# A change to a kernel

A Trainium2 kernel in raw Bass. Each change is traced through the code before it is run; then its result is given, and at the end why.

## The inputs

From the reference program:

~~~python
kernel_name = 'mk_conv_attn_hybrid_d4_conv_nchw512_r4_17d616'
~~~

The reference program's inputs, by name, type and shape:

~~~text
x: float32 [8, 128, 16, 16]
L0_conv_Wb: float32 [16, 128]
L0_conv_Wc: float32 [16, 128]
L0_conv_Wd: float32 [128, 128]
L0_conv_gamma: float32 [1]
L1_conv_W_qkv: float32 [384, 128]
L1_conv_b_qkv: float32 [384]
L1_conv_W_proj: float32 [128, 128]
L1_conv_b_proj: float32 [128]
L2_ffn_Wg: float32 [128, 8]
L2_ffn_W1: float32 [8, 128, 512]
L2_ffn_b1: float32 [8, 512]
L2_ffn_W2: float32 [8, 512, 128]
L2_ffn_b2: float32 [8, 128]
L3_attn_rope_cos: float32 [512, 16]
L3_attn_rope_sin: float32 [512, 16]
L3_attn_W_q: float32 [128, 128]
L3_attn_W_k: float32 [128, 128]
L3_attn_W_v: float32 [128, 128]
L3_attn_W_o: float32 [128, 128]
L3_attn_q_norm_w: float32 [16]
L3_attn_k_norm_w: float32 [16]
L3_ffn_router: float32 [128, 8]
L3_ffn_shared_gate: float32 [128, 64]
L3_ffn_shared_up: float32 [128, 64]
L3_ffn_shared_down: float32 [64, 128]
L3_ffn_W_gate: float32 [8, 128, 64]
L3_ffn_W_up: float32 [8, 128, 64]
L3_ffn_W_down: float32 [8, 64, 128]
~~~

## The kernel

This version passes the check below. Parts that the changes do not touch are left out, as marked.

~~~python
from contextlib import ExitStack
import concourse.bass as bass
from concourse import mybir
from concourse.alu_op_type import AluOpType as ALU
F32 = mybir.dt.float32
BF16 = mybir.dt.bfloat16
I32 = mybir.dt.int32
U32 = mybir.dt.uint32
ACT = mybir.ActivationFunctionType
AX = mybir.AxisListType
P = 128
IMAGES = 8
N = 256
# ... lines 14 to 20 left out
SLOTS = 4
# ... lines 22 to 25 left out
WIN = 32
KEYS = WIN + P
NO_KEY = -1.0e30
class Signal:
    def __init__(self, sem, per, ahead):
        self.sem, self.per, self.ahead = sem, per, per if ahead else 0
    def after(self, turn, count=None):
        return turn * self.per + self.ahead + (self.per if count is None else count)
    def before(self, turn):
        return turn * self.per + self.ahead
class Chain:
    def __init__(self, eng, sem, idle=None):
        self.eng, self.sem, self.idle, self.count, self.base = eng, sem, idle, 0, 0
    def turn(self, i, steps):
        self.base, self.count = i * steps, 0
    def __call__(self, ins):
        ins.then_inc(self.sem, 1)
        self.count += 1
        self.eng.wait_ge(self.sem, self.base + self.count)
        if self.idle is not None:
            self.eng.sem_inc(self.idle, 1)
    def ended(self, steps):
        assert self.count == steps, f"a turn has {self.count} linked steps, not {steps}"
def kernel_body(nc, A, out):
    with ExitStack() as ctx:
# ... lines 51 to 54 left out
        def signal(name, per, ahead=False):
            return Signal(sem(name), per, ahead)
        bank = [ctx.enter_context(nc.psum_tensor(f"bank{k}", [P, 512], F32)) for k in range(8)]
# ... lines 58 to 107 left out
        E_s = sb("E_s", [P, SLOTS, NT, N])
        ET_s = sb("ET_s", [P, SLOTS, 2, N])
# ... lines 110 to 134 left out
        def rsqrt(on, link, a, n, fused=True):
# ... lines 136 to 167 left out
        with nc.Block() as block:
            @block.sync
            def _(sp):
# ... lines 171 to 193 left out
                for h in range(HEADS):
                    sp.dma_start(Wo3[32 * (h % SLOTS):32 * (h % SLOTS) + HD, h // SLOTS, :],
# ... lines 196 to 281 left out
        s_ET, s_ETs, s_O = signal("l0_ET", 2), signal("l0_ET_stored", 2), signal("l0_O", 2)
# ... lines 283 to 285 left out
        with nc.Block() as block:
# ... lines 287 to 292 left out
            def _(pe):
                pe.sem_inc(ps_d.sem, ps_d.ahead)
                with pe.Fori(0, GROUPS) as i:
# ... lines 296 to 314 left out
                    for b in range(PAIR):
# ... lines 316 to 320 left out
                        ins.then_inc(s_ET.sem, 1)
                    pe.wait_ge(a_st.sem, a_st.after(i, 4))
                    for b in range(PAIR):
                        pe.wait_ge(s_ETs.sem, s_ETs.after(i, b + 1))
                        for t in range(NT):
                            for kt in range(NT):
                                ins = nc.tensor.matmul(bank[b][:, t * P:(t + 1) * P],
                                                       ET_s[:, b, kt, t * P:(t + 1) * P], v_s[:, b * NT + kt, :],
# ... lines 329 to 338 left out
            def _(act):
                with act.Fori(0, GROUPS) as i:
                    act.wait_ge(ps_x.sem, ps_x.after(i))
                    act.wait_ge(s_done.sem, s_done.before(i))
                    nc.scalar.copy(xT_s[:, :], bank[0][:, :]).then_inc(a_st.sem, 1)
                    act.wait_ge(ps_q.sem, ps_q.after(i, 1))
                    nc.scalar.copy(q_s[:, :], bank[1][0:16, :]).then_inc(a_st.sem, 1)
                    act.wait_ge(ps_q.sem, ps_q.after(i, 2))
                    nc.scalar.copy(k_s[:, :], bank[2][0:16, :]).then_inc(a_st.sem, 1)
                    act.wait_ge(ps_d.sem, ps_d.after(i))
                    nc.scalar.copy(v_s[:, :, :].rearrange("p t c -> p (t c)"), bank[3][:, :]).then_inc(a_st.sem, 1)
# ... lines 350 to 356 left out
            def _(dve):
# ... lines 358 to 360 left out
                with dve.Fori(0, GROUPS) as i:
# ... lines 362 to 366 left out
                    for b in range(PAIR):
                        dve.wait_ge(s_ET.sem, s_ET.after(i, b + 1))
                        nc.vector.tensor_copy(ET_s[:, b, :, :].rearrange("p k n -> p (k n)"), bank[6 + b][:, :]).then_inc(s_ETs.sem, 1)
# ... lines 370 to 420 left out
        def read_stack(sp, image, b, done):
# ... lines 422 to 425 left out
            for n, count in ((0, 3), (3, 3), (6, 2)):
                sp.dma_start(stack[n * HD:(n + count) * HD, b, 1, :, :].rearrange("p h n -> p (h n)"),
                             rows[1][0:count * HD, :]).then_inc(done.sem, 16)
        xs_in = [signal(f"l1_xs_in{b}", 16) for b in range(2)]
        p_q, p_v, a_qk, v_st = signal("l1_qk", 2 * 2), signal("l1_v", 2, True), signal("l1_qk_stored", 2, True), signal("l1_v_stored", 2, True)
        s_c1, s_r1, s_c2, s_c3 = (signal("l1_part1", 2), signal("l1_rest1", 2), signal("l1_part2", 2),
                                  signal("l1_part3", 2, True))
        s_out = [signal(f"l1_parts_in_dram{b}", 6 * 16, True) for b in range(2)]
        s_vpad = sem("v_pads_set")
        qk_in = [signal(f"l1_stack_in{b}", STACK_DMAS * 16) for b in range(PAIR)]
        with nc.Block() as block:
            @block.sync
            def _(sp):
                for b in range(2):
                    sp.sem_inc(s_out[b].sem, s_out[b].ahead)
                for i in range(GROUPS // 2):
                    for b in range(2):
                        sp.wait_ge(p_v.sem, p_v.after(i, b - 1))
                        sp.dma_start(xs2[:, b, :], XN_C[:, bass.ds((i * 2 + b) * W, W)]).then_inc(xs_in[b].sem, 16)
                    if i == 1:
                        sp.wait_ge(s_out[0].sem, s_out[0].after(0))
                        read_stack(sp, bass.ds(0, 1), 0, qk_in[0])
                    for b in range(2):
                        sp.wait_ge(s_c1.sem, s_c1.after(i, b + 1))
                        write_parts(sp, parts, i * 2 + b, b, 0, s_out[b])
                        sp.wait_ge(s_c2.sem, s_c2.after(i, b + 1))
                        write_parts(sp, parts, i * 2 + b, b, 1, s_out[b])
                        sp.wait_ge(s_c3.sem, s_c3.after(i, b + 1))
                        write_parts(sp, parts, i * 2 + b, b, 2, s_out[b])
                for b in range(2):
                    sp.wait_ge(s_out[b].sem, s_out[b].after(GROUPS // 2 - 1))
            @block.tensor
            def _(pe):
                pe.sem_inc(p_v.sem, p_v.ahead)
                with pe.Fori(0, GROUPS // 2) as i:
                    for b in range(2):
                        pe.wait_ge(xs_in[b].sem, xs_in[b].after(i))
                        pe.wait_ge(a_qk.sem, a_qk.after(i, b - 1))
                        for kind in range(2):
                            nc.tensor.matmul(bank[3 * b + kind][:, :], Wqk1[:, kind, :], xs2[:, b, :],
                                             start=True, stop=True).then_inc(p_q.sem, 1)
                        pe.wait_ge(v_st.sem, v_st.after(i, b - 1))
                        for t in range(TILES):
                            ins = nc.tensor.matmul(bank[3 * b + 2][:, t * P:(t + 1) * P], xs2[:, b, t * P:(t + 1) * P],
                                                   WvT[:, :], start=True, stop=True)
                        ins.then_inc(p_v.sem, 1)
            @block.scalar
            def _(act):
                act.sem_inc(a_qk.sem, a_qk.ahead)
                with act.Fori(0, GROUPS // 2) as i:
                    for b in range(2):
                        act.wait_ge(s_c3.sem, s_c3.after(i, b - 1))
                        for kind in range(2):
                            act.wait_ge(p_q.sem, p_q.after(i, 2 * b + kind + 1))
                            ins = nc.scalar.activation(qk_f[:, b, kind, :], bank[3 * b + kind][:, :], ACT.Identity,
                                                       bias=bqk[:, kind:kind + 1], scale=HD ** -0.5 if kind == 0 else 1.0)
                        ins.then_inc(a_qk.sem, 1)
                        act.wait_ge(s_out[b].sem, s_out[b].before(i))
                        act.wait_ge(a_qk.sem, a_qk.after(i, b + 1))
                        nc.scalar.copy(parts[:, b, 0, :, :], qk_f[:, b, :, :]).then_inc(s_c1.sem, 1)
                    for b in range(2):
                        act.wait_ge(s_r1.sem, s_r1.after(i, b + 1))
                        nc.scalar.copy(parts[:, b, 1, :, :], qk_f[:, b, :, :]).then_inc(s_c2.sem, 1)
            @block.vector
            def _(dve):
                dve.sem_inc(s_c3.sem, s_c3.ahead)
                dve.sem_inc(v_st.sem, v_st.ahead)
                with dve.Fori(0, GROUPS // 2) as i:
                    for b in range(2):
                        dve.wait_ge(p_v.sem, p_v.after(i, b + 1))
                        nc.vector.tensor_tensor(vall[:, bass.ds((i * 2 + b) * W, W)].rearrange("p (t c) -> p t c", c=P),
                                                bank[3 * b + 2][:, :].rearrange("p (t c) -> p t c", c=P),
                                                bv_all[:, None, :].broadcast_to([P, TILES, P]), ALU.add).then_inc(v_st.sem, 1)
                        dve.wait_ge(s_c1.sem, s_c1.after(i, b + 1))
                        nc.vector.tensor_tensor(qk_f[:, b, :, :], qk_f[:, b, :, :], parts[:, b, 0, :, :], ALU.subtract).then_inc(s_r1.sem, 1)
                    for b in range(2):
                        dve.wait_ge(s_c2.sem, s_c2.after(i, b + 1))
                        nc.vector.tensor_tensor(parts[:, b, 2, :, :], qk_f[:, b, :, :], parts[:, b, 1, :, :], ALU.subtract).then_inc(s_c3.sem, 1)
            @block.gpsimd
            def _(pool):
                nc.gpsimd.memset(v_pad[:, :, :, :, :], 0.0).then_inc(s_vpad, 1)
                pool.wait_ge(s_vpad, 1)
# ... lines 508 to 513 stand in the diff
        def all_turns(eng, steps):
            for s in range(UNITS):
                steps(0, s, True)
            with eng.Fori(1, GROUPS) as i:
                for s in range(UNITS):
                    steps(i, s, True)
            for s in range(HEADS + KEEP + 1):
                steps(GROUPS, s, False)
# ... lines 522 to 534 stand in the diff
            with nc.Block() as block:
                @block.sync
                def _(sp):
                    read_stack(sp, bass.ds(1, 1), 1, qk_in[1])
                    with sp.Fori(1, GROUPS) as i:
                        for b in range(PAIR):
                            sp.wait_ge(s_S.sem, s_S.after(i, (b - 1) * HEADS))
                            read_stack(sp, bass.ds(i * PAIR + b, 1), b, qk_in[b])
                @block.tensor
                def _(pe):
                    pe.sem_inc(s_S.sem, s_S.ahead)
                    pe.sem_inc(s_PV.sem, s_PV.ahead)
                    def scores(i, u):
                        b, h, j = u // HEADS % PAIR, u % HEADS, u % SLOTS
                        if h == 0:
                            pe.wait_ge(qk_in[b].sem, qk_in[b].after(i))
                        if exists(i, u - SLOTS):
                            pe.wait_ge(s_E.sem, s_E.after(i, u - SLOTS + 1))
                        q, k = stack[:, b, 0, h, :], stack[:, b, 1, h, :]
                        if windowed:
                            nc.tensor.matmul(bank[j][:, 0:2 * KEYS], identb[:, :], bandb[:, :, :].rearrange("p t s -> p (t s)"),
                                             start=True, stop=False, skip_group_check=True)
                            nc.tensor.matmul(bank[j][:, WIN:KEYS], q[:, 0:P], k[:, 0:P],
                                             start=False, stop=False, skip_group_check=True)
                            nc.tensor.matmul(bank[j][:, KEYS:2 * KEYS], q[:, P:N], k[:, P - WIN:N],
                                             start=False, stop=True, skip_group_check=True).then_inc(s_S.sem, 1)
                        else:
                            for t in range(NT):
                                ins = nc.tensor.matmul(bank[j][:, t * N:(t + 1) * N], q[:, t * P:(t + 1) * P], k,
                                                       start=True, stop=True)
                            ins.then_inc(s_S.sem, 1)
# ... lines 566 to 572 stand in the diff
                                                          Ew[:, u % SLOTS, a:a + P], ident[:, :])
                        else:
                            for t in range(NT):
                                for kt in range(NT):
                                    ins = nc.tensor.transpose(bank[4 + u % 2][:, kt * N + t * P:kt * N + (t + 1) * P],
                                                              E_s[:, u % SLOTS, t, kt * P:(kt + 1) * P], ident[:, :])
# ... lines 579 to 585 stand in the diff
                                pe.wait_ge(s_o.sem, s_o.after(i, image))
                        rows, at = slice(32 * (h % SLOTS), 32 * (h % SLOTS) + 32), h // SLOTS * N
                        if windowed:
                            for t in range(NT):
                                nc.tensor.matmul(bank[6][rows, at + t * P:at + (t + 1) * P], v_pad[:, b, t, h, :],
                                                 ET_s[:, u % SLOTS, 0, t * P:(t + 1) * P], start=True, stop=(t == 0),
                                                 skip_group_check=True)
                            nc.tensor.matmul(bank[6][rows, at + P:at + N], v_pad[P - WIN:P, b, 0, h, :],
                                             ET_s[P - WIN:P, u % SLOTS, 1, 0:P], start=False, stop=True,
                                             skip_group_check=True).then_inc(s_PV.sem, 1)
                        else:
                            for kt in range(NT):
                                ins = nc.tensor.matmul(bank[6][rows, at:at + N], v_pad[:, b, kt, h, :],
                                                       ET_s[:, u % SLOTS, kt, :], start=(kt == 0), stop=(kt == NT - 1))
                            ins.then_inc(s_PV.sem, 1)
                    def steps(i, s, new):
                        r, image = s % HEADS, s // HEADS - 1
                        if new:
                            scores(i, s)
                        if exists(i, s - ET_LAG) and (new or s < ET_LAG):
                            turn_exp(i, s - ET_LAG)
                        if exists(i, s - PV_LAG) and (new or s < PV_LAG):
                            values(i, s - PV_LAG)
                        if r == SPREAD and exists(i, image) and (new or image < 0):
                            pe.wait_ge(s_rx.sem, s_rx.after(i, image + 1))
                            if exists(i, image - 1):
                                pe.wait_ge(s_done.sem, s_done.after(i, image))
                            for half in range(2):
                                for t in range(NT):
                                    ins = nc.tensor.transpose(bank[7][:, half * N + t * P:half * N + (t + 1) * P],
                                                              rx[:, t, half, :], ident[:, :])
                            ins.then_inc(s_rT.sem, 1)
                        if r == PROJECT and exists(i, image - 1):
                            pe.wait_ge(s_oT.sem, s_oT.after(i, image))
                            for t in range(NT):
                                for half in range(2):
                                    ins = nc.tensor.matmul(bank[7][:, t * P:(t + 1) * P], oT[:, half, t * P:(t + 1) * P],
                                                           Wp[:, half, :], start=(half == 0), stop=(half == 1))
                            ins.then_inc(s_y.sem, 1)
                        if r == TURN and exists(i, image - 1):
                            pe.wait_ge(s_xn.sem, s_xn.after(i, image))
                            for t in range(NT):
                                a = (image - 1) % PAIR * N + t * P
                                ins = nc.tensor.transpose(bank[7][:, N + t * P:N + (t + 1) * P], xn_s[:, a:a + P], ident[:, :])
                            ins.then_inc(s_xT.sem, 1)
                    all_turns(pe, steps)
                @block.scalar
                def _(act):
                    def steps(i, s, new):
                        r, image = s % HEADS, s // HEADS - 1
                        if r == NORMALISE and exists(i, image - 1):
                            b = (image - 1) % PAIR
                            act.wait_ge(s_rs.sem, s_rs.after(i, image))
                            for t in range(b * NT, (b + 1) * NT):
                                ins = nc.scalar.activation(xn_s[:, t * P:(t + 1) * P], r_s[:, t * P:(t + 1) * P], ACT.Identity,
                                                           bias=shift[:, t:t + 1], scale=rstd[:, t:t + 1])
                            ins.then_inc(s_xn.sem, 1)
                        if r == KEEP and exists(i, image - 1):
                            act.wait_ge(s_xT.sem, s_xT.after(i, image))
                            hold(act)
                            nc.scalar.copy(XN_C[:, bass.ds(i * W + (image - 1) * N, N)], bank[7][:, N:2 * N]).then_inc(s_done.sem, 1)
                        if r == STORE and exists(i, image) and (new or image < 0):
                            if exists(i, image - 1):
                                act.wait_ge(s_oT.sem, s_oT.after(i, image))
                            act.wait_ge(s_PV.sem, s_PV.after(i, (image + 1) * HEADS))
                            nc.scalar.copy(o_raw[:, :, :].rearrange("p f n -> p (f n)"), bank[6][:, :]).then_inc(s_o.sem, 1)
                        if new:
                            act.wait_ge(s_nm.sem, s_nm.after(i, s + 1))
                            if exists(i, s - SLOTS):
                                act.wait_ge(s_ET.sem, s_ET.after(i, s - SLOTS + 1))
                            for t in range(NT):
                                if windowed:
                                    to, of = (Ew[:, s % SLOTS, 0:P], bank[s % SLOTS][:, WIN:KEYS]) if t == 0 else (
                                        Ew[:, s % SLOTS, P:P + KEYS], bank[s % SLOTS][:, KEYS:2 * KEYS])
                                else:
                                    to, of = E_s[:, s % SLOTS, t, :], bank[s % SLOTS][:, t * N:(t + 1) * N]
                                ins = nc.scalar.activation(to, of,
# ... lines 663 to 668 stand in the diff
                    link = Chain(dve, s_link)
                    STEPS = 3
                    def steps(i, s, new):
                        r, image = s % HEADS, s // HEADS - 1
                        if new:
                            dve.wait_ge(s_S.sem, s_S.after(i, s + 1))
                            nc.vector.tensor_reduce(negmax[:, s // HEADS, s % HEADS, :],
# ... lines 676 to 682 stand in the diff
                            nc.vector.tensor_copy(ET_s[:, u % SLOTS, :, :].rearrange("p k n -> p (k n)")[:, 0:turned],
                                                  bank[4 + u % 2][:, 0:turned]).then_inc(s_ETs.sem, 1)
                        if r == STORE and exists(i, image) and (new or image < 0):
                            if exists(i, image - 1):
                                dve.wait_ge(s_rx.sem, s_rx.after(i, image))
                            dve.wait_ge(s_E.sem, s_E.after(i, (image + 1) * HEADS))
                            nc.vector.reciprocal(rinv[:, image % PAIR, :, :], rowsum[:, image % PAIR, :, :]).then_inc(s_ri.sem, 1)
                        if r == SCALE and exists(i, image) and (new or image < 0):
                            dve.wait_ge(s_rT.sem, s_rT.after(i, image + 1))
                            dve.wait_ge(s_o.sem, s_o.after(i, image + 1))
                            nc.vector.tensor_tensor(oT[:, :, :].rearrange("p f n -> p (f n)"), o_raw[:, :, :].rearrange("p f n -> p (f n)"),
                                                    bank[7][:, :], ALU.mult).then_inc(s_oT.sem, 1)
                        if r == ADD and exists(i, image - 1):
                            image -= 1
                            b = image % PAIR
                            link.turn(i * PAIR + image, STEPS)
                            dve.wait_ge(s_kept.sem, s_kept.after(i, image - 1))
                            dve.wait_ge(s_y.sem, s_y.after(i, image + 1))
                            link(nc.vector.tensor_tensor(r_s[:, b * N:(b + 1) * N], bank[7][:, 0:N],
                                                         R[:, bass.ds(i * W + image * N, N)], ALU.add))
                            for t in range(b * NT, (b + 1) * NT):
                                ins = nc.vector.bn_stats(stats[:, t, :], r_s[:, t * P:(t + 1) * P])
                            link(ins)
                            hold(dve)
                            for t in range(b * NT, (b + 1) * NT):
                                ins = nc.vector.bn_aggr(mv[:, t, :], stats[:, t, :])
                            link(ins)
                            dve.sem_inc(s_mv.sem, 1)
                            link.ended(STEPS)
                    all_turns(dve, steps)
                @block.gpsimd
                def _(pool):
                    link = Chain(pool, s_link_p, idle)
                    def pad(i, b):
                        pool.wait_ge(s_PV.sem, s_PV.after(i, (b - 1) * HEADS))
                        hold(pool)
                        nc.gpsimd.tensor_copy(v_pad[:, b, :, :, 0:HD],
                                              vall[:, bass.ds(i * W + b * N, N)].rearrange("p (t h d) -> p t h d", t=NT, d=HD)).then_inc(s_v.sem, 1)
                    def spread(i, image):
                        if exists(i, image - 1):
                            pool.wait_ge(s_rT.sem, s_rT.after(i, image))
                        pool.wait_ge(s_ri.sem, s_ri.after(i, image + 1))
                        hold(pool)
                        nc.gpsimd.tensor_copy(rx[:, :, :, :].rearrange("p t f (j r) -> p t (f j) r", r=32),
                                              rinv[:, image % PAIR, :, :].rearrange("p h t -> p t h")[:, :, :, None].broadcast_to([P, NT, HEADS, 32])
                                              ).then_inc(s_rx.sem, 1)
                    def rsqrt_image(i, image):
                        a = image % PAIR * NT
                        link.turn(i * PAIR + image, RSQRT_POOL + 2)
                        pool.wait_ge(s_mv.sem, s_mv.after(i, image + 1))
                        hold(pool)
                        link(nc.gpsimd.tensor_scalar(var[:, a:a + NT], mv[:, a:a + NT, 1], 1e-5, None, ALU.add))
                        rsqrt(nc.gpsimd, link, a, NT, fused=False)
                        link(nc.gpsimd.tensor_tensor(shift[:, a:a + NT], mv[:, a:a + NT, 0], rstd[:, a:a + NT], ALU.mult))
                        nc.gpsimd.tensor_scalar(shift[:, a:a + NT], shift[:, a:a + NT], -1.0, None, ALU.mult).then_inc(s_rs.sem, 1)
                        link.ended(RSQRT_POOL + 2)
                    def keep(i, image):
                        b = image % PAIR
                        pool.wait_ge(s_xn.sem, s_xn.after(i, image + 1))
                        hold(pool)
                        if not windowed:
                            nc.gpsimd.tensor_copy(XN_T[:, bass.ds(i * W + image * N, N)], xn_s[:, b * N:(b + 1) * N])
                        nc.gpsimd.tensor_copy(R[:, bass.ds(i * W + image * N, N)], r_s[:, b * N:(b + 1) * N]).then_inc(s_kept.sem, 1)
                    pool.sem_inc(s_kept.sem, s_kept.ahead)
                    def turn(i):
                        pad(i, 0)
                        if exists(i, -2):
                            rsqrt_image(i, -2)
                        if exists(i, -1):
                            spread(i, -1)
                        if exists(i, -2):
                            keep(i, -2)
                        pad(i, 1)
                        if exists(i, -1):
                            rsqrt_image(i, -1)
                        spread(i, 0)
                        if exists(i, -1):
                            keep(i, -1)
                    turn(0)
                    with pool.Fori(1, GROUPS) as i:
# ... lines 763 to 778 left out
        s_ET, s_ETs, s_O = signal("l2_ET", 2), signal("l2_ET_stored", 2), signal("l2_O", 2)
# ... lines 780 to 783 left out
        with nc.Block() as block:
# ... lines 785 to 790 left out
            def _(pe):
                pe.sem_inc(s_S.sem, s_S.ahead)
                with pe.Fori(0, GROUPS) as i:
# ... lines 794 to 801 left out
                    for b in range(PAIR):
# ... lines 803 to 807 left out
                        ins.then_inc(s_ET.sem, 1)
                    for b in range(PAIR):
                        pe.wait_ge(s_ETs.sem, s_ETs.after(i, b + 1))
                        for t in range(NT):
                            for kt in range(NT):
                                ins = nc.tensor.matmul(bank[4 + b][:, t * P:(t + 1) * P], ET_s[:, b, kt, t * P:(t + 1) * P],
# ... lines 814 to 832 left out
            def _(act):
                act.sem_inc(s_done.sem, s_done.ahead)
                with act.Fori(0, GROUPS) as i:
# ... lines 836 to 843 left out
                    nc.scalar.copy(xc_s[:, :], bank[6][:, :]).then_inc(s_xTs.sem, 1)
                    act.wait_ge(s_gap.sem, s_gap.after(i))
                    nc.scalar.activation(gate[:, 1, :], gate[:, 0, :], ACT.Exp).then_inc(s_e.sem, 1)
                    for w in range(2):
                        act.wait_ge(s_pb.sem, s_pb.after(i, w + 1))
                        hold(act)
                        nc.scalar.copy(PB[:, bass.ds(i * 2 * W + w * W, W)], bank[w][:, :]).then_inc(s_done.sem, 1)
            @block.vector
            def _(dve):
                link = Chain(dve, s_link)
                STEPS = 3 + NORM + 3
                with dve.Fori(0, GROUPS) as i:
# ... lines 856 to 860 left out
                    for b in range(PAIR):
                        dve.wait_ge(s_ET.sem, s_ET.after(i, b + 1))
                        nc.vector.tensor_copy(ET_s[:, b, :, :].rearrange("p k n -> p (k n)"), bank[2 + b][:, :]).then_inc(s_ETs.sem, 1)
# ... lines 864 to 898 left out
        with nc.Block() as block:
# ... lines 900 to 944 left out
            def _(act):
                act.sem_inc(s_done.sem, s_done.ahead)
                with act.Fori(0, GROUPS) as i:
# ... lines 948 to 957 left out
                    nc.scalar.copy(XN_C[:, bass.ds(i * W, W)], bank[5][:, :]).then_inc(s_done.sem, 1)
# ... lines 959 to 987 left out
        with nc.Block() as block:
# ... lines 989 to 1027 left out
            def _(act):
                act.sem_inc(s_st.sem, s_st.ahead)
                with act.Fori(0, GROUPS // 2) as i:
                    for b in range(2):
                        act.wait_ge(s_qp.sem, s_qp.after(i, b - 1))
                        for t in range(TILES):
                            act.wait_ge(s_proj.sem, s_proj.after(i, b * TILES + t + 1))
                            hold(act)
                            ins = nc.scalar.copy(qk3[:, b, t, :], bank[t][:, 0:2 * P])
                            if t == TILES - 1:
                                ins.then_inc(s_qks.sem, 1)
                            nc.scalar.copy(vall[:, bass.ds((i * 2 + b) * W + t * P, P)], bank[t][:, 2 * P:3 * P]).then_inc(s_st.sem, 1)
                        act.wait_ge(s_qks.sem, s_qks.after(i, b + 1))
                        nc.scalar.activation(qa[:, b, :, :], qk3[:, b, :, :], ACT.Square).then_inc(s_sq.sem, 1)
                    for b in range(2):
                        act.wait_ge(s_out[b].sem, s_out[b].before(i))
                        act.wait_ge(s_qT.sem, s_qT.after(i, b + 1))
                        for kind in range(2):
                            ins = nc.scalar.copy(parts3[:, b, 0, kind, :], bank[4 + 2 * b + kind][:, :])
                        ins.then_inc(s_c1.sem, 1)
                    for b in range(2):
                        act.wait_ge(s_r1.sem, s_r1.after(i, b + 1))
                        nc.scalar.copy(parts3[:, b, 1, :, :], rest3[:, b, :, :]).then_inc(s_c2.sem, 1)
# ... lines 1051 to 1113 left out
        with nc.Block() as block:
# ... lines 1115 to 1129 left out
            def _(act):
                act.wait_ge(s_sh, 1)
                nc.scalar.activation(pr[:, 1, :, :], pr[:, 0, :, :], ACT.Exp).then_inc(s_pe, 1)
                for g in range(GROUPS):
                    act.wait_ge(s_rT, (g + 1) * TILES)
                    nc.scalar.copy(R_C[:, g * W:(g + 1) * W], bank[g][:, :]).then_inc(s_rc, 1)
                for g in range(GROUPS):
                    act.wait_ge(s_wT, (g + 1) * TILES)
                    nc.scalar.copy(wT[:, g * W:(g + 1) * W], bank[g][0:PARTS * EXPERTS, :])
# ... lines 1139 to 1257 left out
~~~

## The check

Each version is built for the chip and then run in the instruction-level simulator with its race detector on. The run must end, and the outputs must be finite and agree with the reference within bounds. A version can fail by a data race, a semaphore race, a deadlock, NaN or inf, wrong values, a read of memory that it has not written, or a refusal by the build. The simulator fills memory that was never written with NaN and refuses most reads of bytes that still belong to an earlier tile.

## Change 1, to the kernel above

~~~diff
--- before.py
+++ after.py
@@ -508,6 +508,7 @@
         prep1.close()
         UNITS = PAIR * HEADS
         ET_LAG, PV_LAG = 2, 3
+        ON_ACT = 4
         def exists(i, n):
             return n >= 0 or not (isinstance(i, int) and i == 0)
         STORE, SPREAD, SCALE, PROJECT, ADD, NORMALISE, TURN, KEEP = 3, 6, 7, 0, 1, 5, 5, 6
@@ -522,13 +523,16 @@
         def attention(name, windowed, Wp, qk_in):
             s_v = signal(name + "_v_padded", PAIR)
             s_S, s_nm, s_E = signal(name + "_scores", UNITS, True), signal(name + "_negmax", UNITS), signal(name + "_exp", UNITS)
-            s_ET, s_ETs, s_PV = signal(name + "_ET", UNITS), signal(name + "_ET_stored", UNITS), signal(name + "_PV", UNITS, True)
+            s_ET, s_PV = signal(name + "_ET", UNITS), signal(name + "_PV", UNITS, True)
+            s_ETs, s_ETa = signal(name + "_ET_stored", UNITS - UNITS // ON_ACT), signal(name + "_ET_stored_act", UNITS // ON_ACT)
             s_o, s_rx, s_rT, s_oT, s_y = (signal(name + "_o", PAIR), signal(name + "_rinv_spread", PAIR), signal(name + "_rinvT", PAIR),
                                           signal(name + "_oT", PAIR), signal(name + "_y", PAIR))
             s_ri, s_mv, s_rs = signal(name + "_rinv", PAIR), signal(name + "_moments", PAIR), signal(name + "_rstd", PAIR)
             s_xn, s_xT, s_kept, s_done = (signal(name + "_xn", PAIR), signal(name + "_xnT", PAIR), signal(name + "_xn_kept", PAIR, True),
                                           signal(name + "_done", PAIR))
             s_link, s_link_p = sem(name + "_steps"), sem(name + "_pool_steps")
+            def stored(u):
+                return (s_ETa, u // ON_ACT + 1) if u % ON_ACT == ON_ACT - 1 else (s_ETs, u + 1 - (u + 1) // ON_ACT)
             width = 2 * (KEYS if windowed else N)
             turned = 3 * P if windowed else 2 * N
             Ew = E_s[:, :, :, :].rearrange("p j t n -> p j (t n)")[:, :, 0:P + KEYS]
@@ -566,7 +570,8 @@
                     def turn_exp(i, u):
                         pe.wait_ge(s_E.sem, s_E.after(i, u + 1))
                         if exists(i, u - 2):
-                            pe.wait_ge(s_ETs.sem, s_ETs.after(i, u - 1))
+                            of, count = stored(u - 2)
+                            pe.wait_ge(of.sem, of.after(i, count))
                         if windowed:
                             for n, a in enumerate((0, P + WIN, WIN)):
                                 ins = nc.tensor.transpose(bank[4 + u % 2][:, n * P:(n + 1) * P],
@@ -579,7 +584,8 @@
                         ins.then_inc(s_ET.sem, 1)
                     def values(i, u):
                         image, b, h = u // HEADS, u // HEADS % PAIR, u % HEADS
-                        pe.wait_ge(s_ETs.sem, s_ETs.after(i, u + 1))
+                        of, count = stored(u)
+                        pe.wait_ge(of.sem, of.after(i, count))
                         if h == 0:
                             pe.wait_ge(s_v.sem, s_v.after(i, image + 1))
                             if exists(i, image - 1):
@@ -663,6 +669,13 @@
                                                            ACT.Exp, bias=negmax[:, s // HEADS, s % HEADS, t:t + 1],
                                                            accum_out=rowsum[:, s // HEADS, s % HEADS, t:t + 1])
                             ins.then_inc(s_E.sem, 1)
+                        u = s - ET_LAG
+                        if exists(i, u) and (new or u < 0) and u % ON_ACT == ON_ACT - 1:
+                            act.wait_ge(s_ET.sem, s_ET.after(i, u + 1))
+                            if exists(i, u - SLOTS):
+                                act.wait_ge(s_PV.sem, s_PV.after(i, u - SLOTS + 1))
+                            nc.scalar.copy(ET_s[:, u % SLOTS, :, :].rearrange("p k n -> p (k n)")[:, 0:turned],
+                                           bank[4 + u % 2][:, 0:turned]).then_inc(s_ETa.sem, 1)
                     all_turns(act, steps)
                 @block.vector
                 def _(dve):
@@ -676,7 +689,7 @@
                                                     bank[s % SLOTS][:, 0:width].rearrange("p (t k) -> p t k", t=NT),
                                                     AX.X, ALU.max, negate=True).then_inc(s_nm.sem, 1)
                         u = s - ET_LAG
-                        if exists(i, u) and (new or u < 0):
+                        if exists(i, u) and (new or u < 0) and u % ON_ACT != ON_ACT - 1:
                             dve.wait_ge(s_ET.sem, s_ET.after(i, u + 1))
                             if exists(i, u - SLOTS):
                                 dve.wait_ge(s_PV.sem, s_PV.after(i, u - SLOTS + 1))
~~~

### Trace

1. The hunks, in order.
 - Constants: adds `ON_ACT = 4`.
 - Signals: `s_ETs` shrinks to `UNITS - UNITS // ON_ACT` per turn. A new `s_ETa` carries `UNITS // ON_ACT`, and `stored(u)` picks signal and count.
 - PE `turn_exp`: the guard for reusing `bank[4 + u % 2]` goes through `stored(u - 2)`.
 - PE `values`: the guard for reading `ET_s` goes through `stored(u)`.
 - ACT `steps`: adds a copy of `bank[4 + u % 2]` into `ET_s[:, u % SLOTS]` for every fourth unit, incrementing `s_ETa`.
 - DVE `steps`: skips those units.

2. Constants. `SLOTS = 4`. `PAIR` and `HEADS` are in left-out lines. `bank[6]` is 512 wide, with columns `h // SLOTS * N` and rows `32 * (h % SLOTS)`, and it is copied whole, which fits HEADS = 8. `PAIR` indexes two buffers, so UNITS = 16, `s_ETs` is 12 per turn and `s_ETa` is 4.

3. Does `stored` count correctly for u ≥ 0? DVE units are 0,1,2,4,5,6,8,9,10,12,13,14. u=0 gives 1, u=2 gives 3, u=4 gives 5-1=4, u=6 gives 7-1=6, u=8 gives 9-2=7 and u=14 gives 15-3=12. ACT units 3,7,11,15 give 1,2,3,4. Each is exactly the ordinal of its own copy.

4. Does it hold for negative u, which occurs at the seam of a turn? u=-1: -1 % 4 = 3, so `s_ETa` with -1//4+1 = 0, threshold 4i, all earlier ACT copies including unit 15. u=-2: -1-(-1) = 0, threshold 12i, unit 14. u=-3: -2-(-1) = -1, threshold 12i-1, unit 13. `turn_exp` at s=0 has u=-2 and asks `stored(-4)`: -3-(-1) = -2, threshold 12i-2, unit 12. All match, because Python floors.

5. Are increments and thresholds aligned per engine? Turn 0 on ACT: s=5, 9, 13 copy u=3, 7, 11; u=-1 at s=1 is excluded by `exists(0, -1)`. Each later turn has s=1 (u=-1), 5, 9, 13, so `s_ETa` goes 3, then 4, 5, 6, 7. In the tail, `(new or u < 0)` admits s=1 with u=-1, and the new block stands outside `if new:`, so the last unit is copied. The final value is 4·GROUPS, and PE's last `values(GROUPS, -1)` waits for 4·GROUPS. DVE in the tail copies only u=-2, ending at 12·GROUPS. The totals close.

6. Could either wait be met by mixed increments? `s_ETs` is raised by DVE only and `s_ETa` by ACT only. Each rises in its engine's order, ScalarE and VectorE queues being strict FIFO by the Trainium skill's PSUM page. Splitting the signal is what prevents an ACT increment from standing for a DVE one.

7. Is bank 4/5 exposed to two engines? ACT units are odd, so ACT reads only bank 5. u=1: DVE reads bank 5. PE's `turn_exp(3)` waits `stored(1)` = (`s_ETs`, 2) before overwriting. ACT reads after `s_ET.after(i, 4)`. `turn_exp(5)` waits `stored(3)` = (`s_ETa`, 1), and DVE's read of u=5 waits `s_ET` 6. So DVE, PE and ACT follow each other on bank 5. Across the seam, `turn_exp(i, 1)` waits `stored(-1)` = 4i, the ACT copy of unit 15. The bank × quadrant collision rule of the skill's PSUM page is respected, as are the writes and reads themselves.

8. Is `ET_s` slot 3 safe? Only units with u%4==3 use it, all now ACT's. Its overwrite waits `s_PV.after(i, u - 3)`: for u=7 that is ahead+4, units 0..3 consumed. For u=-1 it is count -4, covering unit 11 of the previous turn, the slot's last reader. PE reads it after `stored(u)`. In the windowed form, PE reads columns 0:256 and 256:384; the copy covers `turned` = 384. Nothing unwritten is read.

9. Which orders did the removed DVE copy or PE's old wait give besides? The next DVE reduce has its own `s_S` wait. A new `negmax` write is behind `s_S`, hence behind PE's `s_E(u-4)` and the previous turn's exp. `bank[s % SLOTS]` is rewritten after `s_E`, which followed `s_nm`. `oT`, `rinv`, `r_s` and bank 7 hang on `s_rT`, `s_rx`, `s_kept`, `s_oT`, `s_done` and `s_xn`, and bank 6 on `s_o`. None went through `s_ETs`.

10. Can ACT block on itself? At step 5 ACT runs NORMALISE (waits `s_rs`), exp(5), then waits `s_ET` 4. PE's step 5 issues `scores(5)`, `turn_exp(3)`, `values(2)`, and only then TURN, which waits `s_xn`. `s_xn` comes from NORMALISE, earlier on ACT. `s_rs` comes from Pool after DVE's ADD at step 1, which needs PE's PROJECT at step 0. `turn_exp(3)` needs exp(3) and DVE's copy of u=1, from step 3. No cycle.

11. PE's step 6 `values(3)` needs ACT's step 5 copy. Its `scores(6)` needs exp(2), and exp(6) needs `scores(6)`. At step 11, STORE on ACT waits PV of unit 7, done at PE step 10. That needs the ACT copy of u=7 at step 9. At the seam, STORE at s=3 waits unit -1's PV from PE step 2, which needs the ACT copy at s=1. ACT step 1 waits `s_ET` for unit -1, issued by PE step 1 after `scores(1)` and exp(-1). The chain always runs toward the same or an earlier step.

12. Is the ACT copy legal? ScalarE reads PSUM and writes SBUF, as the skill's PSUM page allows. Source and destination are both [128, turned], the operands DVE had. One semaphore more per attention call is small; the total sits in left-out lines.

13. Local names: `of, count` in PE functions shadow nothing used later. ACT's `of` belongs to exp and is finished with by then.

14. Weighing: counts, seam, banks, slots and waits all agree. The riskiest new access is ACT's read of bank 5 at the turn seam, closed by `s_ET.after(i, 0)` before it and `stored(-1)` in `turn_exp(i, 1)` after it. The forecast is that the version passes.

Verdict before the run: it passes the check (chance of passing: 93 in 100).

### Result

The version passed the check.

## Why change 1 passed

A near version failed with a semaphore race:

~~~text
SemaphoreRace: PE (I-859) waits for semaphore $149 l1_ET_stored >= 4, which can be met by Activation (I-1325) (incremented it to 4) and also by DVE (I-1586) (incremented it to 5): on hardware the wait may pass after either.
~~~

From that version to this one:

~~~diff
--- before.py
+++ after.py
@@ -524,5 +524,6 @@
             s_v = signal(name + "_v_padded", PAIR)
             s_S, s_nm, s_E = signal(name + "_scores", UNITS, True), signal(name + "_negmax", UNITS), signal(name + "_exp", UNITS)
-            s_ET, s_ETs, s_PV = signal(name + "_ET", UNITS), signal(name + "_ET_stored", UNITS), signal(name + "_PV", UNITS, True)
+            s_ET, s_PV = signal(name + "_ET", UNITS), signal(name + "_PV", UNITS, True)
+            s_ETs, s_ETa = signal(name + "_ET_stored", UNITS - UNITS // ON_ACT), signal(name + "_ET_stored_act", UNITS // ON_ACT)
             s_o, s_rx, s_rT, s_oT, s_y = (signal(name + "_o", PAIR), signal(name + "_rinv_spread", PAIR), signal(name + "_rinvT", PAIR),
                                           signal(name + "_oT", PAIR), signal(name + "_y", PAIR))
@@ -531,4 +532,6 @@
                                           signal(name + "_done", PAIR))
             s_link, s_link_p = sem(name + "_steps"), sem(name + "_pool_steps")
+            def stored(u):
+                return (s_ETa, u // ON_ACT + 1) if u % ON_ACT == ON_ACT - 1 else (s_ETs, u + 1 - (u + 1) // ON_ACT)
             width = 2 * (KEYS if windowed else N)
             turned = 3 * P if windowed else 2 * N
@@ -568,5 +571,6 @@
                         pe.wait_ge(s_E.sem, s_E.after(i, u + 1))
                         if exists(i, u - 2):
-                            pe.wait_ge(s_ETs.sem, s_ETs.after(i, u - 1))
+                            of, count = stored(u - 2)
+                            pe.wait_ge(of.sem, of.after(i, count))
                         if windowed:
                             for n, a in enumerate((0, P + WIN, WIN)):
@@ -581,5 +585,6 @@
                     def values(i, u):
                         image, b, h = u // HEADS, u // HEADS % PAIR, u % HEADS
-                        pe.wait_ge(s_ETs.sem, s_ETs.after(i, u + 1))
+                        of, count = stored(u)
+                        pe.wait_ge(of.sem, of.after(i, count))
                         if h == 0:
                             pe.wait_ge(s_v.sem, s_v.after(i, image + 1))
@@ -668,9 +673,8 @@
                         if exists(i, u) and (new or u < 0) and u % ON_ACT == ON_ACT - 1:
                             act.wait_ge(s_ET.sem, s_ET.after(i, u + 1))
-                            act.wait_ge(s_ETs.sem, s_ETs.after(i, u))
                             if exists(i, u - SLOTS):
                                 act.wait_ge(s_PV.sem, s_PV.after(i, u - SLOTS + 1))
                             nc.scalar.copy(ET_s[:, u % SLOTS, :, :].rearrange("p k n -> p (k n)")[:, 0:turned],
-                                           bank[4 + u % 2][:, 0:turned]).then_inc(s_ETs.sem, 1)
+                                           bank[4 + u % 2][:, 0:turned]).then_inc(s_ETa.sem, 1)
                     all_turns(act, steps)
                 @block.vector
~~~

The easiest place to break was `values(3)`, where PE reads slot 3 of `ET_s`, filled by Activation, while DVE fills slot 0 for unit 4. In the near version both engines raised `s_ETs`. Activation waited `s_ETs.after(i, u)`, so its increment for unit 3 came after DVE's three. Nothing held DVE's copy of unit 4 behind Activation's copy: it waits for `s_ET` 5 and for `s_PV` of unit 0. PE issues `turn_exp(4)` before `values(3)` in step 6, and that transpose waits only for unit 4's exp, which Activation issues before its copy of unit 3, and for unit 2's copy. So PE's wait for 4 could be met by DVE's increment with unit 3 not yet stored. The message names this: Activation took `l1_ET_stored` to 4, DVE to 5, and PE's wait for 4 can be met by either. The wait is likely that of `values(3)`; `turn_exp(5)` has the same threshold.

This version gives each engine its own signal, and `stored(u)` returns that engine's ordinal: unit 3 is `s_ETa` 1, unit 4 is `s_ETs` 4. Python's floor division keeps this right at the seam, where `stored(-1)` is `s_ETa` with count 0, all 4i earlier Activation copies.

The deciding rule, one wait met by increments of two unordered engines, comes from the message. The code supplies the missing order.

On a chip. No chip run of this version is shown, and a pass in the simulator leaves that open.

The trace in hindsight. The forecast was right. Step 6 decided it: each signal has one producer, so a DVE increment cannot stand for an Activation one, which is the fault the near version's message reports. Steps 3 and 4 carry the rest, with ordinals recounted as 1 to 12 for DVE, 1 to 4 for Activation, and matching values at negative units. The pass settles in the simulator the doubts of steps 10 and 11 about a cycle, and step 12's doubt about the added semaphore, whose total stood in left-out lines. Step 2 inferred `PAIR` from its use as a buffer index; its declaration is left out.

To carry over. When part of a loop's work moves to a second engine, check that every wait on the shared completion count can be met by one engine's compute increments only, or that each increment the wait does not count is ordered after the wait or after the increments it counts; then recount the split ordinals at negative indices across the loop seam.
